# A change to a kernel

A Trainium2 kernel in raw Bass. Each change is traced through the code before it is run; then its result is given, and at the end why.

## The inputs

The reference program's inputs, by name, type and shape:

~~~text
x: float32 [8, 112, 512]
ctx_512: float32 [8, 375, 128]
L0_xattn_Wq: float32 [2048, 512]
L0_xattn_w_kc_q: float32 [16, 128, 384]
L0_xattn_w_kc_kv: float32 [16, 128, 128]
L0_xattn_W_qr: float32 [16, 384, 64]
L0_xattn_W_kr: float32 [16, 128, 64]
L0_xattn_Wo: float32 [512, 2048]
L0_ffn_gate_weight: float32 [8, 512]
L0_ffn_w_gate: float32 [8, 352, 512]
L0_ffn_w_up: float32 [8, 352, 512]
L0_ffn_w_down: float32 [8, 512, 352]
L0_ffn_sw_gate: float32 [704, 512]
L0_ffn_sw_up: float32 [704, 512]
L0_ffn_sw_down: float32 [512, 704]
L1_xattn_Wq: float32 [512, 512]
L1_xattn_Wkv_expand: float32 [1024, 128]
L1_xattn_Wout: float32 [512, 512]
L1_ffn_up_weight: float32 [2048, 512]
L1_ffn_down_weight: float32 [512, 2048]
L1_ffn_up_scale: float32 [2048]
L1_ffn_down_scale: float32 [512]
L1_ffn_output_scale: float32 [1]
L2_xattn_Wq: float32 [2048, 512]
L2_xattn_w_kc_q: float32 [16, 128, 384]
L2_xattn_w_kc_kv: float32 [16, 128, 128]
L2_xattn_W_qr: float32 [16, 384, 64]
L2_xattn_W_kr: float32 [16, 128, 64]
L2_xattn_Wo: float32 [512, 2048]
L2_ffn_weight: float32 [512, 512]
L2_ffn_bias: float32 [512]
L3_xattn_Wq: float32 [2048, 512]
L3_xattn_w_kc_q: float32 [16, 128, 384]
L3_xattn_w_kc_kv: float32 [16, 128, 128]
L3_xattn_W_qr: float32 [16, 384, 64]
L3_xattn_W_kr: float32 [16, 128, 64]
L3_xattn_Wo: float32 [512, 2048]
L3_ffn_gate_w: float32 [512, 16]
L3_ffn_expert_bias: float32 [16]
L3_ffn_shared_gate_w: float32 [512, 256]
L3_ffn_shared_up_w: float32 [512, 256]
L3_ffn_shared_down_w: float32 [256, 512]
L3_ffn_experts_gate_up: float32 [16, 512, 512]
L3_ffn_experts_down: float32 [16, 256, 512]
~~~

## The kernel

This version passes the check below. Parts that the changes do not touch are left out, as marked.

~~~python
from contextlib import ExitStack
import concourse.bass as bass
from concourse import mybir
ALU = mybir.AluOpType
ACT = mybir.ActivationFunctionType
F32 = mybir.dt.float32
AX_X = mybir.AxisListType.X
STAGES = 8
B, S, D = 8, 112, 512
L, DC = 375, 128
T = B * S
P = 128
C = D // P
HALVES = 2
HT = T // HALVES
BH = B // HALVES
KC, KP = 3, L // 3
LE = L + L % 2
HEADS = 16
QC = 3
R = 64
H1, HD1 = 16, 32
EPS = 1e-5
HUGE = 3.0e38
MASKED = -3.0e38
# ... lines 26 to 33 stand in the diff
def slots_of(table, p, a, last):
    def keep(name):
        if name.startswith(FOR_NEXT):
# ... lines 37 to 49 left out
    def __init__(self, names, at, per=0, i=0):
        self.at, self.per, self.i = at, per, i
# ... lines 52 to 84 left out
def build(nc, x_in, ctx_t, ctx_r, tabs_q, tabs_k, tabs_r, mask_in, ident_in,
          latent, gates, bias3, glu_gu, glu_dn, glu_sel, w1q, w1kv, w1o,
          up1, dn1, dn1s, out1s, w2, b2, out):
    GLU_E = [g.shape[2] for g in gates]
    GLU_N = [w.shape[0] for w in glu_gu]
    SGN_N = up1.shape[0]
    ctx = ExitStack()
    with ctx:
        def sb(name, shape, dt=F32):
            return ctx.enter_context(nc.sbuf_tensor(name, shape, dt))
        def sem(name):
            return ctx.enter_context(nc.semaphore(name))
# ... lines 97 to 100 left out
        xn = sb("xn", [P, C, T])
        with nc.sbuf_tensor("sq", [P, C, T], F32) as sq:
            pass
        x_lo = sb("x_lo", [P, C, T], F32R)
        x_hi = sb("x_hi", [P, C, T], F32R)
        xs = [x_hi, x_lo]
        var = sb("var", [S, B])
        nwt = sb("nwt", [S, 3, B])
        rstd = sb("rstd", [S, B])
        half_pow = sb("half_pow", [S, B])
        diag = sb("diag", [S, B, S])
        ident = sb("ident", [P, P])
# ... lines 113 to 122 left out
        gate_w = [sb(f"gate_w{n}", [P, C, e]) for n, e in enumerate(GLU_E)]
# ... lines 124 to 131 left out
        w_qk = sb("w_qk", [R, QC * P + DC])
        w_q = sb("w_q", [P, C, P])
        w_kc = sb("w_kc", [P, QC, P])
        w_vo = sb("w_vo", [P, DC + D])
# ... lines 136 to 140 left out
        wb = sb("wb", [P, DC])
        ww_f = sb("ww_f", [P, QC, DC])
        with ExitStack() as space:
# ... lines 144 to 146 left out
            ww = parts("ww", [P, QC, DC])
# ... lines 148 to 169 left out
        with ExitStack() as space:
# ... lines 171 to 179 left out
            rt = [[sb(f"rt{n}_{k}", [S, B, e]) for k in range(6)] for n, e in enumerate(GLU_E)]
            rs = [[sb(f"rs{n}_{k}", [S, B]) for k in range(5)] for n in range(2)]
        with ExitStack() as space:
            q1 = sb("q1", [P, 2, C, S])
            k1 = sb("k1", [P, 2, C, S])
            v1 = sb("v1", [S, 2, D])
# ... lines 186 to 195 left out
        bank = [ctx.enter_context(nc.psum_tensor(f"bank{n}", [P, 512], F32)) for n in range(8)]
# ... lines 197 to 209 left out
        w2_sum = sem("w2_sum")
        ln_mean = sem("ln_mean")
        ln_centred = sem("ln_centred")
# ... lines 213 to 226 stand in the diff
        x_hi_set, x_split = sem("x_hi_set"), [sem(f"x_split{h}") for h in range(HALVES)]
        qb_hi, qb_split = sem("qb_hi"), [sem(f"qb_split{h}") for h in range(HALVES)]
        kv_hi, kv_split = sem("kv_hi"), sem("kv_split")
# ... lines 230 to 258 left out
        q1_ready, q1_kept = sem("q1_ready"), sem("q1_kept")
# ... lines 260 to 272 left out
        at = 0
        ring_at["lat0"] = at
        at = latent_blocks(ROPE_SLOTS, at)[1]
# ... lines 276 to 280 left out
        at = latent_blocks(FOLD_SLOTS, at)[1]
        ring_at["lat2"] = at
        at = latent_blocks(ROPE_SLOTS, at)[1]
# ... lines 284 to 295 left out
        splits_before = {0: 0, 1: 1, 3: 2, 4: 3, 6: 4, 7: 5}
        def half(h):
            return slice(h * HT, (h + 1) * HT)
        def queries(b):
            return slice(b * S, (b + 1) * S)
        def layer_input_ready(eng, stage):
# ... lines 302 to 312 left out
            elif stage == 6:
                eng.wait_ge(t2_added, HALVES * C)
        @block.sync
        def _(sp):
            sp.dma_start(x[:, :, :], x_in).then_inc(x_loaded, 16)
            sp.dma_start(ident[:, :], ident_in).then_inc(consts_loaded, 16)
            sp.dma_start(rope_q[:, :, :, :], tabs_q).then_inc(consts_loaded, 16)
            def context_loads():
                sp.dma_start(rot_t[0:DC // 2, :, :], ctx_t[DC // 2:DC]).then_inc(ctx_loaded, 16)
                sp.dma_start(rot_t[DC // 2:DC, :, :], ctx_t[0:DC // 2]).then_inc(ctx_loaded, 16)
                sp.dma_start(rope_t[:, :, :], tabs_k).then_inc(ctx_loaded, 16)
                sp.dma_start(kv_t[:, :, 0:L], ctx_t).then_inc(ctx_loaded, 16)
                sp.dma_start(kv_r[:, :, :, :], ctx_r).then_inc(ctx_loaded, 16)
# ... lines 326 to 349 stand in the diff
                def load(i, first):
                    for j in range(2):
                        if not first:
                            sp.wait_ge(gu_split[j], i + r0)
                        sp.dma_start(w_gu[:, j, :, :], glu_gu[n][2 * i + j]).then_inc(gu_in[j], 16)
                    if n or not first:
                        sp.wait_ge(sel_kept, i + g0)
                    sp.dma_start(w_sel[:, :, :], glu_sel[n][i]).then_inc(sel_in, 16)
                    if not first:
                        sp.wait_ge(dn_split, i + r0)
                    sp.dma_start(w_dn[:, :, 0:D], glu_dn[n][i]).then_inc(dn_in, 16)
# ... lines 361 to 363 left out
            def sign_loads():
                def load(i):
                    for j in range(2):
                        sp.wait_ge(gu_split[j], i + rounds_at["sgn"])
                        sp.dma_start(w_gu[:, j, 0:C, :], up1[2 * i + j]).then_inc(up_in[j], 16)
                    sp.wait_ge(dn_split, i + rounds_at["sgn"])
                    sp.dma_start(w_dn[:, :, :], dn1[i]).then_inc(dn1_in, 16)
                with sp.Fori(0, SGN_N // 2) as i:
                    load(i)
            def small_loads():
                sp.dma_start(w2s[:, :, :], w2).then_inc(w2_loaded, 16)
                sp.dma_start(w2b[:, :], b2).then_inc(gates_loaded, 16)
                sp.dma_start(mask[:, :], mask_in).then_inc(mask_loaded, 16)
                for n in range(2):
                    sp.dma_start(gate_w[n][:, :, :], gates[n]).then_inc(gates_loaded, 16)
                sp.dma_start(ebias[:, :], bias3.partition_broadcast(S)).then_inc(gates_loaded, 16)
                sp.dma_start(sdn[:, :], dn1s).then_inc(scales_loaded, 16)
                sp.dma_start(s_out[:, :], out1s.partition_broadcast(P)).then_inc(scales_loaded, 16)
# ... lines 382 to 403 left out
        def _(pe):
            def layer_norm(s):
# ... lines 406 to 408 left out
                for h in range(HALVES):
                    for c in range(C):
                        mm = pe.matmul(bank[h][:, 0:HT], ones[:, :], x[:, c, half(h)], start=(c == 0), stop=(c == C - 1))
                        if s in (2, 4) and h == 0 and c == 0:
                            mm.then_inc(dn_used, 1)
                    mm.then_inc(ln_mean, 1)
                for b in range(B):
# ... lines 416 to 424 stand in the diff
            def ring_bank(ring, name):
                k = ring.bank(name)
# ... lines 427 to 431 left out
            def parts_product(out, ws, xs_, first=True, last=True):
                for k, (w, v) in enumerate(zip(ws, xs_)):
                    for m, (a, b) in enumerate(((0, 0), (0, 1), (1, 0))[:3 if len(w) == 2 else 2]):
# ... lines 435 to 437 left out
            def latent_attention(n, rope, s):
                def head(ring, slots, p, a, last, more):
# ... lines 440 to 442 left out
                    def fold_scores():
                        pe.wait_ge(w_in["w_qk"], 16 * (gp_ + 1))
# ... lines 445 to 449 left out
                    def q(h):
                        if h == 0:
                            pe.wait_ge(q_split, gp_ + 1)
                        if h == 1 and last is None and a is None:
                            pe.wait_ge(x_split[1], C * (splits_before[s] + 1))
                        o = ring_bank(ring, f"q{h}")
                        mms = parts_product(o[:, 0:HT], [[w[:, c, :] for w in ws_q] for c in range(C)],
                                            [[v[:, c, half(h)] for v in xs] for c in range(C)])
                        for k, mm in enumerate(mms):
                            if h == 0 and k == 0:
                                mm.then_inc(w_used["w_qk"], 1)
                            if h == 0 and k == 1:
                                mm.then_inc(w_used["w_kc"], 1)
                        mm.then_inc(ring_ready, 1)
                    def big(name):
                        c, h = "abc".index(name[0]), int(name[1])
                        if c == 0:
                            kept(ring, f"q{h}", name)
                            if h == 0:
                                pe.wait_ge(w_in["w_kc"], 16 * (gp_ + 1))
                        o = ring_bank(ring, name)
                        pe.matmul(o[:, 0:HT], w_kc[:, c, :], q_t[:, half(h)], start=True, stop=True).then_inc(ring_ready, 1)
                    def fold_b():
                        kept(ring, "ww", "wb")
                        pe.wait_ge(w_in["w_kc"], 16 * (gp_ + 1))
                        o = ring_bank(ring, "wb")
# ... lines 476 to 483 stand in the diff
                            kept(ring, "ww", f"p{h}")
                            pe.wait_ge(qb_split[h], QC * (p + ropes_at[n] + 1))
                        else:
                            kept(ring, "wb", f"p{h}")
                            kept(ring, f"q{h}", f"p{h}")
                        o = ring_bank(ring, f"p{h}")
# ... lines 490 to 498 stand in the diff
                    def fold_out(name):
                        if name == "v0":
                            pe.wait_ge(w_in["w_vo"], 16 * (ga + 1))
                        o = ring_bank(ring, name)
                        k, width = int(name[1]), D // outs_of[n]
                        pe.matmul(o[:, 0:width], w_vo[:, 0:DC], w_vo[:, DC + k * width:DC + (k + 1) * width],
                                  start=True, stop=True).then_inc(ring_ready, 1)
                    def project(name, g):
                        m = int(name[1])
                        h, c = m // C, m % C
                        if c == 0:
                            pe.wait_ge(ctx_kept, g * HALVES + h + 1)
# ... lines 511 to 515 left out
                        mms = parts_product(o[:, 0:HT], [[w[:, c * P:(c + 1) * P] for w in vo]], [[v[:, half(h)] for v in ctxs]])
                        for k, mm in enumerate(mms):
                            if m == 1 and k == 0:
                                mm.then_inc(w_used["w_vo"], 1)
# ... lines 520 to 537 left out
                    def scores(b):
# ... lines 539 to 544 left out
                        mms = parts_product(bank[4 + b % 2][0:S, 0:LE], [[v[:, queries(b)] for v in qps]],
# ... lines 546 to 557 left out
                    def values(g, b):
                        if n == 0 and last is None and b == 0:
                            pe.wait_ge(rope_r_step, B + 2)
                        if b % BH == 0 and not (isinstance(g, int) and g + b == 0):
                            pe.wait_ge(ctx_kept, g * HALVES + b // BH)
# ... lines 563 to 581 left out
                pe.wait_ge(x_split[0], C * (splits_before[s] + 1))
                run_latent(pe, table[n], ring_at[f"lat{n}"], head)
            def glu_layer(n, name, s):
# ... lines 585 to 594 stand in the diff
                mm.then_inc(logits_ready, 1)
                def hidden(i, h, j, first):
                    ring = Ring(GLU_HALF, at0 + h * len(GLU_HALF), 2 * len(GLU_HALF), i)
                    if h == 0:
                        pe.wait_ge(gu_split[j], i + r0 + 1)
                        if first:
                            pe.wait_ge(x_split[0], C * (splits_before[s] + 1))
                    elif first and j == 0:
                        pe.wait_ge(x_split[1], C * (splits_before[s] + 1))
                    for k, kind in enumerate("gu"):
                        o = ring_bank(ring, f"{kind}{j}")
                        mms = parts_product(o[:, 0:HT], [[w[:, j, k * C + c, :] for w in ws_gu] for c in range(C)],
# ... lines 607 to 645 left out
            def down(i, h, r0, ws, needs):
# ... lines 647 to 650 left out
                for c in range(C):
                    if not (isinstance(u, int) and u == 0):
                        pe.wait_ge(down_added, C * (u - 1) + c + 1)
                    mms = parts_product(bank[4 + c][:, 0:HT], [[w[:, j, c * P:(c + 1) * P] for w in ws] for j in range(2)],
# ... lines 655 to 661 left out
            def plain_attention(s):
# ... lines 663 to 689 left out
                def values(b, side, r):
                    if r == 0 and not (isinstance(b, int) and b == 0):
                        pe.wait_ge(c1_kept, b)
                    pe.wait_ge(p1_kept, 4 * b + r + 1)
                    for c in range(C):
                        mm = pe.matmul(bank[3][r * HD1:(r + 1) * HD1, c * S:(c + 1) * S],
                                       v1[:, side, c * P + r * HD1:c * P + (r + 1) * HD1],
                                       pt1[:, r % 2, c * S:(c + 1) * S], start=True, stop=True)
                    if r == 3:
                        mm.then_inc(c1_ready, 1)
                def batch(b, side, more):
# ... lines 701 to 713 stand in the diff
                            pe.wait_ge(q1_kept, 3 * b + 4)
                            query(b + 1, 1 - side)
                        if r == 2 and not first:
                            if more:
                                pe.wait_ge(q1_kept, 3 * b + 5)
                            project(b - 1)
                        if r == 3 and more:
                            if first:
                                pe.wait_ge(q1_kept, 3 * b + 5)
# ... lines 723 to 729 left out
                pe.wait_ge(ln_done, HALVES * C * (s + 1))
                pe.wait_ge(w1_loaded, 16 * N_W1)
                key(0, 0)
                pe.wait_ge(q1_kept, 1)
                query(0, 0)
                pe.wait_ge(q1_kept, 2)
# ... lines 736 to 742 left out
            def sign_layer(s):
                r0, at0, N = rounds_at["sgn"], ring_at["sgn"], SGN_N // 2
                pe.wait_ge(ln_done, HALVES * C * (s + 1))
                def hidden(i, h, first):
                    ring = Ring(SIGN_ROUND, at0, 4, i)
                    for j in range(2):
                        if h == 0:
                            pe.wait_ge(gu_split[j], i + r0 + 1)
                            if first and j == 0:
                                pe.wait_ge(x_split[0], C * (splits_before[s] + 1))
                        elif first and j == 0:
                            pe.wait_ge(x_split[1], C * (splits_before[s] + 1))
                        o = ring_bank(ring, f"{h}{j}")
                        mms = parts_product(o[:, 0:HT], [[ws_gu[0][:, j, c, :]] for c in range(C)],
# ... lines 757 to 773 left out
            def ternary_layer(s):
                pe.wait_ge(ln_done, HALVES * C * (s + 1))
# ... lines 776 to 808 left out
        def _(act):
            def squares(s):
                for h in range(HALVES):
                    for c in range(C):
                        act.wait_ge(ln_centred, HALVES * C * s + C * h + c + 1)
                        act.activation(sq[:, c, half(h)], xn[:, c, half(h)], ACT.Square).then_inc(ln_squared, 1)
                for h in range(HALVES if s in splits_before else 0):
                    for c in range(C):
                        act.wait_ge(ln_done, HALVES * C * s + C * h + c + 1)
                        act.activation(x_hi[:, c, half(h)], xn[:, c, half(h)], ACT.Copy).then_inc(x_hi_set, 1)
            def keep(ring, name, out, width):
                act.wait_ge(ring_ready, ring.count(name))
                rows = out.shape[0]
                act.activation(out, bank[ring.bank(name)][0:rows, 0:width], ACT.Copy)\
                   .then_inc(bank_free[ring.bank(name)], 1)
# ... lines 824 to 831 stand in the diff
                    ga = None if a is None else a + n * HEADS
                    gl = None if last is None else last + n * HEADS
                    def high(name, out, width, done):
                        act.wait_ge(ring_ready, ring.count(name))
                        act.activation(out, bank[ring.bank(name)][:, 0:width], ACT.Copy).then_inc(done, 1)
                    def use(name):
                        if name == "ww" and rope:
                            high("ww", ww[0][:, :, :].rearrange("p c d -> p (c d)"), QC * DC, ww_hi)
                        elif name == "ww":
                            keep(ring, "ww", ww_f[:, :, :].rearrange("p c d -> p (c d)"), QC * DC)
# ... lines 842 to 845 left out
                        elif name[0] == "p":
# ... lines 847 to 849 left out
                            act.activation(qps[0][:, half(h)], qp[:, half(h)], ACT.Copy).then_inc(qp_hi, 1)
# ... lines 851 to 854 left out
                    def turned_high(h):
                        for c in range(QC):
                            act.wait_ge(rope_added, 6 * (p + ropes_at[n]) + 3 * h + c + 1)
                            act.activation(qbs[0][:, c, half(h)], qb[:, c, half(h)], ACT.Copy).then_inc(qb_hi, 1)
                    def exponent(b):
                        act.wait_ge(max_ready, ga * B + b + 1)
                        act.activation(probs[:, b % 2, :], bank[4 + b % 2][0:S, 0:L], ACT.Exp, bias=nmax[:, b:b + 1],
                                       scale=1.0, accum_out=psum_e[:, b:b + 1]).then_inc(exp_ready, 1)
# ... lines 863 to 866 left out
                    def high_ctx(g, h):
                        act.wait_ge(ctx_ready, g * HALVES + h + 1)
                        act.activation(ctxs[0][:, half(h)], bank[7][:, 0:HT], ACT.Copy).then_inc(ctx_hi, 1)
                    for b, (before, after) in enumerate(slots):
# ... lines 871 to 877 left out
                        if b == BH + 2 and a is not None:
# ... lines 879 to 884 left out
                            keep_turned(g, behind)
                        for name in after:
# ... lines 887 to 893 stand in the diff
            def early_split(n, j, rg, r0):
                act.wait_ge(gu_in[j], 16 * (rg + 1))
# ... lines 896 to 898 left out
            def keep_selection(i, rg, r0):
                act.wait_ge(sel_in, 16 * (i + rg + 1))
                if not (isinstance(i, int) and i + r0 == 0):
                    act.wait_ge(sel_used, i + r0)
                act.activation(sel[:, :, :], w_sel[:, :, :], ACT.Copy).then_inc(sel_kept, 1)
            def glu_layer(n, name):
                at0, E, N = ring_at[name], GLU_E[n], GLU_N[n] // 2
# ... lines 906 to 909 left out
                if n == 0:
                    act.wait_ge(route_step, 2)
                    act.activation(rt[n][0][:, :, :], rt[n][0][:, :, :], ACT.Exp).then_inc(route_act, 1)
                else:
                    act.wait_ge(logits_ready, 2)
                    act.activation(rt[n][1][:, :, :].rearrange("s b e -> s (b e)"), bank[4][0:S, 0:B * E],
                                   ACT.Sigmoid).then_inc(route_act, 1)
                r0 = rounds_at[name]
                def split_first(i, j):
                    act.wait_ge(gu_in[j], 16 * (i + rg + 1))
                    if not (isinstance(i, int) and i + r0 == 0):
                        act.wait_ge(gu_used[j], i + r0)
                    act.activation(ws_gu[0][:, j, :, :], w_gu[:, j, :, :], ACT.Copy).then_inc(gu_hi[j], 1)
                def split_second(i):
                    act.wait_ge(dn_in, 16 * (i + rg + 1))
                    if not (isinstance(i, int) and i + r0 == 0):
                        act.wait_ge(dn_used, i + r0)
                    act.activation(ws_dn[0][:, :, :], w_dn[:, :, 0:D], ACT.Copy).then_inc(dn_hi, 1)
                def body(i, first, more):
# ... lines 929 to 959 left out
            def plain_attention():
                def keep_part(out, use, rows, width):
                    act.wait_ge(q1_ready, use)
                    act.activation(out, bank[2][0:rows, 0:width], ACT.Copy).then_inc(q1_kept, 1)
                def keep_key(b, side):
                    keep_part(k1[:, side, :, :].rearrange("p c s -> p (c s)"), 3 * b + 1, P, C * S)
                def keep_query(b, side):
                    keep_part(q1[:, side, :, :].rearrange("p c s -> p (c s)"), 3 * b + 2, P, C * S)
                def keep_value(b, side):
                    keep_part(v1[:, side, :], 3 * b + 3, S, D)
# ... lines 970 to 973 left out
                    act.wait_ge(c1_ready, b + 1)
                    act.activation(c1[:, :], bank[3][:, 0:C * S], ACT.Copy).then_inc(c1_kept, 1)
# ... lines 976 to 992 stand in the diff
                            keep_context(b - 1)
                keep_key(0, 0)
                keep_query(0, 0)
                keep_value(0, 0)
# ... lines 997 to 999 left out
            def sign_layer():
# ... lines 1001 to 1005 left out
                def body(i, more):
# ... lines 1007 to 1011 left out
                    for h in range(HALVES):
                        for j in range(2):
                            act.wait_ge(ring_ready, ring.count(f"{h}{j}"))
                            act.activation(hid[:, h, j, :], bank[ring.bank(f"{h}{j}")][:, 0:HT], ACT.Relu,
                                           scale=sup[:, j:j + 1])\
# ... lines 1017 to 1050 left out
            if STAGES > 7:
                squares(7)
                glu_layer(1, "glu1")
# ... lines 1054 to 1066 stand in the diff
                        else:
# ... lines 1068 to 1095 stand in the diff
                def head(ring, slots, p, a, last, more):
                    ga = None if a is None else a + n * HEADS
                    gl = None if last is None else last + n * HEADS
                    def low(name, out, high, width, done, count):
                        k = ring.bank(name)
                        dve.wait_ge(done, count)
                        dve.tensor_tensor(out, bank[k][:, 0:width], high.bitcast(F32), ALU.subtract).then_inc(bank_free[k], 1)
# ... lines 1103 to 1148 left out
                    def low_turned():
                        for c in range(QC):
                            dve.wait_ge(qb_hi, 6 * (p + ropes_at[n]) + 3 + c + 1)
                            dve.tensor_tensor(qbs[1][:, c, half(1)], qb[:, c, half(1)], qbs[0][:, c, half(1)].bitcast(F32),
                                              ALU.subtract).then_inc(qb_split[1], 1)
                    def low_ctx(g, h):
                        dve.wait_ge(ctx_hi, g * HALVES + h + 1)
                        dve.tensor_tensor(ctxs[1][:, half(h)], bank[7][:, 0:HT], ctxs[0][:, half(h)].bitcast(F32),
                                          ALU.subtract).then_inc(ctx_kept, 1)
# ... lines 1158 to 1175 left out
            def route(n):
                E = GLU_E[n]
                done = [route_end[0] if n else 0]
                score, v, one1, one2, left = (rt[n][k] for k in range(1, 6))
                first = rt[n][0]
                m, den = rs[n][0], rs[n][1]
                def step(ins):
                    ins.then_inc(route_step, 1)
                    done[0] += 1
                    dve.wait_ge(route_step, done[0])
                def wide(t):
                    return t[:, :].unsqueeze(2).broadcast_to([S, B, E])
                rev = revio[n][:, :].unsqueeze(1).broadcast_to([S, B, E])
                logits = bank[4][0:S, 0:B * E].rearrange("s (b e) -> s b e", b=B)
                if n == 0:
                    dve.wait_ge(logits_ready, 1)
                    step(dve.tensor_reduce(m[:, :], logits, AX_X, ALU.max))
                    step(dve.tensor_tensor(first[:, :, :], logits, wide(m), ALU.subtract))
                    dve.wait_ge(route_act, 1)
                    step(dve.tensor_reduce(den[:, :], first[:, :, :], AX_X, ALU.add))
                    step(dve.reciprocal(rs[n][2][:, :], den[:, :]))
                    step(dve.tensor_tensor(score[:, :, :], first[:, :, :], wide(rs[n][2]), ALU.mult))
                    pick = score
                else:
                    dve.wait_ge(route_act, 2)
                    step(dve.tensor_tensor(first[:, :, :], score[:, :, :],
                                           ebias[:, :].unsqueeze(1).broadcast_to([S, B, E]), ALU.add))
# ... lines 1203 to 1219 left out
            def glu_layer(n, name):
# ... lines 1221 to 1224 left out
                def rows(i, h):
                    ring = Ring(GLU_HALF, at0 + h * len(GLU_HALF), 2 * len(GLU_HALF), i)
                    for j in range(2):
# ... lines 1228 to 1230 left out
                        dve.tensor_tensor(hid[:, h, j, :], silu[:, j, :], bank[k][:, 0:HT], ALU.mult).then_inc(bank_free[k], 1)
                def body(i, first):
                    rows(i, 0)
                    if first:
                        for k in range(2):
                            dve.wait_ge(comb_hi, 2 * n + k + 1)
                            dve.tensor_tensor(comb_t[LOW:LOW + E1, half(k)], bank[5 + k][0:E1, 0:HT],
                                              comb_t[0:E1, half(k)].bitcast(F32), ALU.subtract).then_inc(comb_kept, 1)
# ... lines 1239 to 1309 left out
            def context_rest():
# ... lines 1311 to 1323 left out
                dve.tensor_tensor(kv_r[:, :, :, :], kv_r[:, :, :, :], rot_r[:, :, :, :], ALU.add).then_inc(rope_r_step, 1)
            def ternary_scale():
# ... lines 1326 to 1329 left out
                dve.tensor_reduce(w2m[:, 0:1], w2p[:, :], AX_X, ALU.add).then_inc(w2_step, 1)
                dve.wait_ge(w2_sum, 1)
                dve.tensor_scalar(w2m[:, 1:2], bank[7][:, 0:1], 1.0 / (D * D), None, ALU.mult).then_inc(w2_step, 1)
                dve.wait_ge(w2_step, 3)
                dve.tensor_scalar(w2m[:, 2:3], w2m[:, 1:2], 1e-10, None, ALU.add).then_inc(w2_step, 1)
# ... lines 1335 to 1356 left out
            if STAGES > 7:
                layer_norm(7)
                glu_layer(1, "glu1")
# ... lines 1360 to 1367 stand in the diff
                    gp.tensor_tensor(x_lo[:, c, half(1)], xn[:, c, half(1)], x_hi[:, c, half(1)].bitcast(F32),
                                     ALU.subtract).then_inc(x_split[1], 1)
            def latent_attention(n, rope):
                def low_query_weights(g):
                    gp.wait_ge(q_hi, g + 1)
                    gp.tensor_tensor(ws_q[1][:, :, :], w_q[:, :, :], ws_q[0][:, :, :].bitcast(F32), ALU.subtract)\
                      .then_inc(q_split, 1)
                def head(ring, slots, p, a, last, more):
# ... lines 1376 to 1381 left out
                    def low_turned(h, chunks):
                        for c in chunks:
                            gp.wait_ge(qb_hi, 6 * (p + ropes_at[n]) + 3 * h + c + 1)
                            gp.tensor_tensor(qbs[1][:, c, half(h)], qb[:, c, half(h)], qbs[0][:, c, half(h)].bitcast(F32),
                                             ALU.subtract).then_inc(qb_split[h], 1)
                    def low_query(h):
                        gp.wait_ge(qp_hi, 2 * (p + n * HEADS) + h + 1)
                        gp.tensor_tensor(qps[1][:, half(h)], qp[:, half(h)], qps[0][:, half(h)].bitcast(F32),
                                         ALU.subtract).then_inc(qp_lo, 1)
                    if p is None:
                        return
                    if rope:
                        for h in range(HALVES):
                            gp.wait_ge(bank_free[ring.bank(f"a{h}")], ring.uses_before(f"a{h}") + 1)
                            add_turned(h, "b", (0, 1))
# ... lines 1397 to 1405 stand in the diff
            def low_first(j, i, rg, r0):
                gp.wait_ge(gu_hi[j], i + rg + 1)
                gp.tensor_tensor(ws_gu[1][:, j, :, :], w_gu[:, j, :, :], ws_gu[0][:, j, :, :].bitcast(F32), ALU.subtract)\
                  .then_inc(gu_split[j], 1)
            def low_rows(i, h, r0):
                for j in range(2):
                    gp.wait_ge(hid_hi, 4 * (i + r0) + 2 * h + j + 1)
                    gp.tensor_tensor(hids[1][:, h, j, :], hid[:, h, j, :], hids[0][:, h, j, :].bitcast(F32),
                                     ALU.subtract).then_inc(hid_ready, 1)
            def glu_layer(n, name):
                at0, N, r0 = ring_at[name], GLU_N[n] // 2, rounds_at[name]
                rg = 0 if n == 0 else GLU_N[0] // 2
                def body(i, more):
                    for h in range(HALVES):
                        ring = Ring(GLU_HALF, at0 + h * len(GLU_HALF), 2 * len(GLU_HALF), i)
                        if h == 1:
                            gp.wait_ge(dn_hi, i + rg + 1)
                            gp.tensor_tensor(ws_dn[1][:, :, :], w_dn[:, :, 0:D], ws_dn[0][:, :, :].bitcast(F32),
                                             ALU.subtract).then_inc(dn_split, 1)
                            if more:
                                low_first(0, i + 1, rg, r0)
                        for j in range(2):
                            for kind in "us":
                                gp.wait_ge(bank_free[ring.bank(f"{kind}{j}")], ring.uses_before(f"{kind}{j}") + 1)
                            gp.tensor_tensor(hid[:, h, j, :], hid[:, h, j, :], share[:, j, :], ALU.mult).then_inc(hid_made, 1)
# ... lines 1431 to 1440 left out
            def plain_attention():
                def raw_batch(b):
                    gp.tensor_copy(raw_b[:, :], raw_s[:, bass.ds(b, 1), :].rearrange("p a s -> p (a s)")).then_inc(raw_b_ready, 1)
                def batch(b, side, more):
                    for r in range(4):
# ... lines 1446 to 1449 left out
                        if r == 0 and more:
                            gp.wait_ge(q1_kept, 3 * b + 3)
# ... lines 1452 to 1606 left out
~~~

## The check

Each version is built for the chip and then run in the instruction-level simulator with its race detector on. The run must end, and the outputs must be finite and agree with the reference within bounds. A version can fail by a data race, a semaphore race, a deadlock, NaN or inf, wrong values, a read of memory that it has not written, or a refusal by the build. The simulator fills memory that was never written with NaN and refuses most reads of bytes that still belong to an earlier tile.

## Change 1, to the kernel above

~~~diff
--- before.py
+++ after.py
@@ -26,8 +26,9 @@
 MAGIC = 12582912.0
 ROPE_SLOTS = [(["ww", "q0"], []), (["q1"], ["a0"]), (["b0"], ["c0"]), (["a1"], ["t4"]),
               (["b1"], ["t5", "t6"]), (["c1"], ["t7", "v0"]), (["p0"], ["o0", "o1"]), (["o2"], ["o3", "p1"])]
-FOLD_SLOTS = [(["ww"], ["q0"]), (["q1"], []), (["wb"], []), (["t4"], ["t5"]),
-              (["p0"], ["t6"]), (["t7"], ["v0", "v1"]), ([], ["o0", "o1"]), (["o2"], ["o3", "p1"])]
+FOLD_SLOTS = [(["ww", "q0"], []), (["q1"], []), (["wb"], []), (["t4"], ["t5"]),
+              (["t6"], ["t7"]), (["v0", "v1"], []), (["p0"], ["o0", "o1"]), (["o2"], ["o3", "p1"])]
+SPLIT_AFTER = 5
 HIGH_AFTER = (4, 6)
 FOR_NEXT = ("ww", "q", "a", "b", "c", "wb", "p")
 FOR_LAST = ("t",)
@@ -213,14 +214,14 @@
         ln_squared = sem("ln_squared")
         ln_summed = sem("ln_summed")
         ln_var = sem("ln_var")
-        ln_step = sem("ln_step")
+        ln_step = [sem(f"ln_step{h}") for h in range(HALVES)]
         ln_pow = sem("ln_pow")
         ln_spread = sem("ln_spread")
         ln_done = sem("ln_done")
         ring_ready = sem("ring_ready")
         bank_free = [sem(f"bank_free{n}") for n in range(NBANK)]
         w_in = {k: sem(f"{k}_in") for k in ("w_qk", "w_q", "w_kc", "w_vo")}
-        w_used = {k: sem(f"{k}_used") for k in ("w_qk", "w_q", "w_kc", "w_vo")}
+        w_used = {k: sem(f"{k}_used") for k in ("w_qk", "w_kc", "w_vo")}
         q_hi, q_split = sem("q_hi"), sem("q_split")
         qp_lo = sem("qp_lo")
         ww_hi, qp_hi, vo_hi, ctx_hi = sem("ww_hi"), sem("qp_hi"), sem("vo_hi"), sem("ctx_hi")
@@ -326,24 +327,34 @@
                 sp.dma_start(rope_r[:, :, :, :], tabs_r).then_inc(ctx_loaded, 16)
             def latent_loads(n):
                 w = latent[n]
-                def load(h, g):
-                    if n or not isinstance(g, int):
+                def query_loads(h, g):
+                    if n or not isinstance(g, int) or g:
                         sp.wait_ge(w_used["w_qk"], g)
                     sp.dma_start(w_qk[:, :], w["qk"][h]).then_inc(w_in["w_qk"], 16)
-                    if n or not isinstance(g, int):
+                    if n or not isinstance(g, int) or g:
                         sp.wait_ge(q_split, g)
                     sp.dma_start(w_q[:, :, :], w["q"][h]).then_inc(w_in["w_q"], 16)
-                    if isinstance(h, int) and n == 0:
-                        context_loads()
-                        small_loads()
+                def fold_load(h, g):
                     sp.wait_ge(w_used["w_kc"], g + 1)
                     sp.dma_start(w_kc[:, :, :], w["kc"][h]).then_inc(w_in["w_kc"], 16)
-                    if n or not isinstance(g, int):
+                def output_load(h, g):
+                    if n or not isinstance(g, int) or g:
                         sp.wait_ge(w_used["w_vo"], g)
                     sp.dma_start(w_vo[:, :], w["vo"][h]).then_inc(w_in["w_vo"], 16)
-                load(0, n * HEADS)
-                with sp.Fori(1, HEADS) as h:
-                    load(h, h + n * HEADS)
+                at = n * HEADS
+                query_loads(0, at)
+                if n == 0:
+                    context_loads()
+                    small_loads()
+                fold_load(0, at)
+                query_loads(1, at + 1)
+                output_load(0, at)
+                with sp.Fori(1, HEADS - 1) as h:
+                    fold_load(h, h + at)
+                    query_loads(h + 1, h + at + 1)
+                    output_load(h, h + at)
+                fold_load(HEADS - 1, at + HEADS - 1)
+                output_load(HEADS - 1, at + HEADS - 1)
             def glu_loads(n, name):
                 r0 = rounds_at[name]
                 g0 = 0 if n == 0 else GLU_N[0] // 2
@@ -416,9 +427,10 @@
                     if b % BH == 0:
                         pe.wait_ge(ln_summed, 6 * s + 3 * (b // BH + 1))
                     mm = pe.matmul(bank[2][0:S, b:b + 1], sq[:, 0, queries(b)], ones[:, 0:1], start=True, stop=True)
-                mm.then_inc(ln_var, 1)
-                pe.wait_ge(ln_step, 6 * s + 6)
+                    if b % BH == BH - 1:
+                        mm.then_inc(ln_var, 1)
                 for h in range(HALVES):
+                    pe.wait_ge(ln_step[h], 6 * s + 6)
                     pe.matmul(bank[3 + h][:, 0:HT], one[0:S, :],
                               diag[:, h * BH:(h + 1) * BH, :].rearrange("s b t -> s (b t)"),
                               start=True, stop=True).then_inc(ln_spread, 1)
@@ -476,8 +488,6 @@
                         for c in range(QC):
                             mm = pe.matmul(o[:, 0:DC], w_kc[:, c, :], ww_f[:, c, :], start=(c == 0),
                                            stop=(c == QC - 1))
-                            if c == 0:
-                                mm.then_inc(w_used["w_q"], 1)
                         mm.then_inc(ring_ready, 1)
                     def folded_query(h):
                         if rope:
@@ -490,9 +500,8 @@
                         if rope:
                             mms = parts_product(o[:, 0:HT], [[w[:, c, :] for w in ww] for c in range(QC)],
                                                 [[v[:, c, half(h)] for v in qbs] for c in range(QC)])
-                            for k, mm in enumerate(mms):
-                                if h == 0 and k == 0:
-                                    mm.then_inc(w_used["w_q"], 1)
+                            for mm in mms:
+                                pass
                         else:
                             mm = pe.matmul(o[:, 0:HT], wb[:, :], q_t[:, half(h)], start=True, stop=True)
                         mm.then_inc(ring_ready, 1)
@@ -585,10 +594,11 @@
                 r0, at0, E = rounds_at[name], ring_at[name], GLU_E[n]
                 rg = 0 if n == 0 else GLU_N[0] // 2
                 N = GLU_N[n] // 2
-                pe.wait_ge(ln_done, HALVES * C * (s + 1))
                 if n == 0:
                     pe.wait_ge(gates_loaded, 16 * 4)
                 for b in range(B):
+                    if b % BH == 0:
+                        pe.wait_ge(ln_done, HALVES * C * s + C * (b // BH + 1))
                     for c in range(C):
                         mm = pe.matmul(bank[4][0:S, b * E:(b + 1) * E], xn[:, c, queries(b)], gate_w[n][:, c, :],
                                        start=(c == 0), stop=(c == C - 1))
@@ -701,13 +711,15 @@
                     first = isinstance(b, int) and b == 0
                     for r in range(4):
                         if r == 0:
-                            pe.wait_ge(q1_kept, 3 * b + 3)
+                            pe.wait_ge(q1_kept, 3 * b + 2)
                         if not first:
                             pe.wait_ge(s1_masked, 4 * b + r - 3)
                         for c in range(C):
                             mm = pe.matmul(bank[4 + r][0:S, c * S:(c + 1) * S], q1[r * HD1:(r + 1) * HD1, side, c, :],
                                            k1[r * HD1:(r + 1) * HD1, side, c, :], start=True, stop=True)
                         mm.then_inc(s1_ready, 1)
+                        if r == 0:
+                            pe.wait_ge(q1_kept, 3 * b + 3)
                         if r == 0 and more:
                             key(b + 1, 1 - side)
                         if r == 1 and more:
@@ -824,8 +836,6 @@
             def latent_attention(n, rope):
                 def split_query_weights(g, p):
                     act.wait_ge(w_in["w_q"], 16 * (g + 1))
-                    if not (isinstance(g, int) and g == 0):
-                        act.wait_ge(w_used["w_q"], g)
                     act.activation(ws_q[0][:, :, :], w_q[:, :, :], ACT.Copy).then_inc(q_hi, 1)
                 def head(ring, slots, p, a, last, more):
                     gp_ = None if p is None else p + n * HEADS
@@ -887,7 +897,7 @@
                             use(name)
                         if p is not None and rope and b in HIGH_AFTER:
                             turned_high(HIGH_AFTER.index(b))
-                        if more and b == 6:
+                        if more and b == SPLIT_AFTER:
                             split_query_weights(gp_ + 1, p)
                 split_query_weights(n * HEADS, 0)
                 run_latent(act, table[n], ring_at[f"lat{n}"], head)
@@ -976,17 +986,17 @@
                 def batch(b, side, more):
                     first = isinstance(b, int) and b == 0
                     for r in range(4):
+                        if more and r == 0:
+                            keep_key(b + 1, 1 - side)
+                        if more and r == 3:
+                            keep_value(b + 1, 1 - side)
                         act.wait_ge(s1_max, 4 * b + r + 1)
                         for c in range(C):
                             ins = act.activation(s1[:, r, c * S:(c + 1) * S], s1[:, r, c * S:(c + 1) * S], ACT.Exp,
                                                  bias=m1[:, r, c:c + 1], scale=1.0, accum_out=z1[:, r, c:c + 1])
                         ins.then_inc(s1_exp, 1)
-                        if more and r == 0:
-                            keep_key(b + 1, 1 - side)
                         if more and r == 1:
                             keep_query(b + 1, 1 - side)
-                        if more and r == 3:
-                            keep_value(b + 1, 1 - side)
                         if not (first and r == 0):
                             keep_turned(4 * b + r - 1, (r - 1) % 4)
                         if r == 1 and not first:
@@ -1054,13 +1064,13 @@
         @block.vector
         def _(dve):
             def layer_norm(s):
-                n0 = 6 * s
                 layer_input_ready(dve, s)
-                for h in range(HALVES):
+                def centre(h):
                     dve.wait_ge(ln_mean, HALVES * s + h + 1)
                     for c in range(C):
                         dve.tensor_tensor(xn[:, c, half(h)], x[:, c, half(h)], bank[h][:, 0:HT], ALU.subtract)\
                            .then_inc(ln_centred, 1)
+                def add_squares(h):
                     for k, (to, c) in enumerate(((0, 1), (2, 3), (0, 2))):
                         if k < 2:
                             dve.wait_ge(ln_squared, HALVES * C * s + C * h + c + 1)
@@ -1068,28 +1078,46 @@
                             dve.wait_ge(ln_summed, 6 * s + 3 * h + k)
                         dve.tensor_tensor(sq[:, to, half(h)], sq[:, to, half(h)], sq[:, c, half(h)], ALU.add)\
                            .then_inc(ln_summed, 1)
-                dve.wait_ge(ln_var, s + 1)
-                dve.tensor_scalar(var[:, :], bank[2][0:S, 0:B], EPS, None, ALU.add).then_inc(ln_step, 1)
-                dve.wait_ge(ln_pow, s + 1)
-                dve.tensor_tensor(nwt[:, 1, :], nwt[:, 0, :], nwt[:, 0, :], ALU.mult).then_inc(ln_step, 1)
-                dve.wait_ge(ln_step, n0 + 2)
-                dve.tensor_tensor(nwt[:, 1, :], nwt[:, 1, :], var[:, :], ALU.mult).then_inc(ln_step, 1)
-                dve.wait_ge(ln_step, n0 + 3)
-                dve.tensor_scalar(nwt[:, 2, :], nwt[:, 1, :], -0.5, 1.5, ALU.mult, ALU.add).then_inc(ln_step, 1)
-                dve.wait_ge(ln_step, n0 + 4)
-                dve.tensor_tensor(rstd[:, :], nwt[:, 0, :], nwt[:, 2, :], ALU.mult).then_inc(ln_step, 1)
-                dve.wait_ge(ln_step, n0 + 5)
-                dve.tensor_tensor(diag[:, :, :], ident[0:S, 0:S].unsqueeze(1).broadcast_to([S, B, S]),
-                                  rstd[:, :].unsqueeze(2).broadcast_to([S, B, S]), ALU.mult).then_inc(ln_step, 1)
-                for h in range(HALVES):
+                def guard(h):
+                    dve.wait_ge(ln_var, HALVES * s + h + 1)
+                    bs = slice(h * BH, (h + 1) * BH)
+                    dve.tensor_scalar(var[:, bs], bank[2][0:S, bs], EPS, None, ALU.add).then_inc(ln_step[h], 1)
+                def deviation(h):
+                    n0, done = 6 * s, ln_step[h]
+                    bs = slice(h * BH, (h + 1) * BH)
+                    dve.wait_ge(ln_pow, HALVES * s + h + 1)
+                    dve.tensor_tensor(nwt[:, 1, bs], nwt[:, 0, bs], nwt[:, 0, bs], ALU.mult).then_inc(done, 1)
+                    dve.wait_ge(done, n0 + 2)
+                    dve.tensor_tensor(nwt[:, 1, bs], nwt[:, 1, bs], var[:, bs], ALU.mult).then_inc(done, 1)
+                    dve.wait_ge(done, n0 + 3)
+                    dve.tensor_scalar(nwt[:, 2, bs], nwt[:, 1, bs], -0.5, 1.5, ALU.mult, ALU.add).then_inc(done, 1)
+                    dve.wait_ge(done, n0 + 4)
+                    dve.tensor_tensor(rstd[:, bs], nwt[:, 0, bs], nwt[:, 2, bs], ALU.mult).then_inc(done, 1)
+                    dve.wait_ge(done, n0 + 5)
+                    dve.tensor_tensor(diag[:, bs, :], ident[0:S, 0:S].unsqueeze(1).broadcast_to([S, BH, S]),
+                                      rstd[:, bs].unsqueeze(2).broadcast_to([S, BH, S]), ALU.mult).then_inc(done, 1)
+                def scale(h):
                     dve.wait_ge(ln_spread, HALVES * s + h + 1)
                     for c in range(C):
                         dve.tensor_tensor(xn[:, c, half(h)], xn[:, c, half(h)], bank[3 + h][:, 0:HT], ALU.mult)\
                            .then_inc(ln_done, 1)
-                for c in range(C if s in splits_before else 0):
-                    dve.wait_ge(x_hi_set, HALVES * C * splits_before[s] + c + 1)
-                    dve.tensor_tensor(x_lo[:, c, half(0)], xn[:, c, half(0)], x_hi[:, c, half(0)].bitcast(F32),
-                                      ALU.subtract).then_inc(x_split[0], 1)
+                def low_part():
+                    for c in range(C):
+                        dve.wait_ge(x_hi_set, HALVES * C * splits_before[s] + c + 1)
+                        dve.tensor_tensor(x_lo[:, c, half(0)], xn[:, c, half(0)], x_hi[:, c, half(0)].bitcast(F32),
+                                          ALU.subtract).then_inc(x_split[0], 1)
+                centre(0)
+                add_squares(0)
+                centre(1)
+                guard(0)
+                add_squares(1)
+                deviation(0)
+                guard(1)
+                scale(0)
+                deviation(1)
+                if s in splits_before:
+                    low_part()
+                scale(1)
             def add_to_x(h, c, psum):
                 return dve.tensor_tensor(x[:, c, half(h)], x[:, c, half(h)], psum, ALU.add)
             def latent_attention(n, rope):
@@ -1360,8 +1388,10 @@
         @block.gpsimd
         def _(gp):
             def power(s):
-                gp.wait_ge(ln_step, 6 * s + 1)
-                gp.tensor_tensor(nwt[:, 0, :], var[:, :], half_pow[:, :], ALU.pow).then_inc(ln_pow, 1)
+                for h in range(HALVES):
+                    bs = slice(h * BH, (h + 1) * BH)
+                    gp.wait_ge(ln_step[h], 6 * s + 1)
+                    gp.tensor_tensor(nwt[:, 0, bs], var[:, bs], half_pow[:, bs], ALU.pow).then_inc(ln_pow, 1)
             def low_x(s):
                 for c in range(C):
                     gp.wait_ge(x_hi_set, HALVES * C * splits_before[s] + C + c + 1)
@@ -1397,9 +1427,9 @@
                             add_turned(h, "c", (2,))
                             if h == 0:
                                 low_turned(h, (0, 1, 2))
-                    low_query(0)
                     if more:
                         low_query_weights(p + n * HEADS + 1)
+                    low_query(0)
                     low_query(1)
                 low_query_weights(n * HEADS)
                 run_latent(gp, table[n], ring_at[f"lat{n}"], head)
~~~

### Trace

1. The hunks in order.
- `FOLD_SLOTS` is reordered; `SPLIT_AFTER = 5` is new.
- `ln_step` becomes two semaphores; `w_used["w_q"]` is dropped.
- SP: `load` is split into `query_loads`, `fold_load` and `output_load`, with query weights one head ahead (`w_qk`, `w_q`, `w_kc`, `w_vo`).
- PE `layer_norm`: `ln_var` rises once per half on `bank[2]`; the `ln_step[h]` wait is per half.
- PE `fold_b` and `folded_query`: the `w_used["w_q"]` increments are removed.
- PE `glu_layer`: the `ln_done` wait is per half (`xn`, `bank[4]`).
- PE `batch`: the `q1_kept` wait is split in two.
- ACT `split_query_weights`: the `w_used["w_q"]` wait is removed (`ws_q[0]`); the call moves to slot 5.
- ACT `batch`: `keep_key` and `keep_value` move ahead of the Exp.
- DVE `layer_norm`: cut into per-half pieces and interleaved (`xn`, `sq`, `var`, `nwt`, `rstd`, `diag`, banks 0 to 4).
- GpSimd `power`: per half. GpSimd `head`: `low_query_weights` moves before `low_query(0)`.

2. Semaphore counts in the layer norm, with BH = 4, HT = 448, C = 4. `ln_step[h]` gets one increment from `guard(h)` and five from `deviation(h)`, six per stage. For s = 0, GpSimd waits for 1, the chain for 2 to 5, PE for 6; for s = 7 the values are 43 and 48. `ln_var` and `ln_pow` rise twice per stage, matching `HALVES * s + h + 1`. `ln_summed` still rises 1 to 3 for half 0 and 4 to 6 for half 1. Each has one incrementing engine.

3. Can the new DVE order deadlock? `guard(0)` needs `ln_var` 1, which PE gives after b = 3, behind `ln_summed >= 3` from `add_squares(0)`, already issued. `guard(1)` needs `ln_summed >= 6` from `add_squares(1)`, also earlier. `scale(0)` needs the h = 0 spread matmul, behind `ln_step[0] >= 6` from `deviation(0)`. `low_part` needs `x_hi_set` 1 to 4; ACT finishes all eight squares (`ln_centred` 8, from `centre(1)`) and then waits `ln_done` 1 to 4 from `scale(0)`. GpSimd's `power` h = 1 needs `guard(1)`, which precedes `deviation(1)`. No cycle forms.

4. `bank[2]` in the layer norm. PE writes `bank[2][0:S, b:b + 1]` for b = 0 to 7. DVE reads `bank[2][0:S, bs]`. In the passing code one read followed `ln_var >= s + 1`, given after all eight matmuls.

5. The new code for s = 0. PE: wait `ln_summed >= 3`, matmuls b = 0 to 3, `ln_var` = 1; wait `ln_summed >= 6`, matmuls b = 4 to 7, `ln_var` = 2. DVE `guard(0)` waits `ln_var >= 1` and reads columns 0:4 on partitions 0 to 111. The b = 4 to 7 matmuls write columns 4 to 7 on the same partitions, the same bank and the same four quadrants. The Trainium skill, "PSUM — Partial Sum Buffer", states that a TensorE write and a VectorE read in one bank and quadrant collide even at disjoint columns, so the guard has to be by bank.

6. Is the `guard(0)` read ordered before the b = 4 write? The only wait in front of b = 4 is `pe.wait_ge(ln_summed, 6 * s + 3 * (b // BH + 1))`, value 6. That increment sits on the third add of `add_squares(1)`, which comes after `guard(0)` in DVE program order. Nothing on this path waits on `ln_step[0]`: `add_squares(1)` waits `ln_squared` 6 and 8 and `ln_summed` 5; PE meets `ln_step[0]` only after b = 7. So the link rests on the DVE queue. The same page gives the VectorE queue as strict FIFO and says engine-attached increments fire on completion. It states completion in program order for matmuls only. Three adds lie between, and the third starts only after `dve.wait_ge(ln_summed, 5)`, that is, after a later-issued add has completed. On a FIFO engine that puts the small read well ahead. This stays open as a moderate risk of a reported bank conflict.

7. The second access, `guard(1)`, follows `ln_var >= 2`, after the last write to `bank[2]`. Spread matmuls go to banks 3 and 4, read by `scale(h)` behind `ln_spread`; h = 1 writes `bank[4]` while `scale(0)` reads `bank[3]`, different banks. `diag[:, bs, :]` halves are disjoint, each closed by `ln_step[h] >= 6s + 6`. `nwt[:, 0, bs]` is read behind `ln_pow`; `var[:, bs]` is read in `deviation(h)` behind `done >= n0 + 2`.

8. PE `glu_layer`. At b = 0 the wait is `ln_done >= 8s + 4`, then matmuls write `bank[4][0:S, 0:E]`. `bank[4]` is `bank[3 + h]` for h = 1. PE wrote the spread for half 1 there at the end of its `layer_norm`, and DVE reads `bank[4][:, 0:HT]` in `scale(1)`, which gives `ln_done` 8s + 5 to 8s + 8. The removed line `pe.wait_ge(ln_done, HALVES * C * (s + 1))` waited for 8s + 8.

9. Does another line hold b = 0 until `scale(1)` has read? For the first GLU layer, s = 1 (the stage after the first latent attention, by `splits_before`; s = 7 pairs with `glu_layer(1, "glu1")`). The printed waits are `gates_loaded >= 64` and `ln_done >= 12`. The value 12 is reached by `scale(0)`, before `deviation(1)`. PE itself passes `ln_step[1] >= 12`, issues the h = 1 spread matmul into `bank[4][:, 0:448]`, and goes straight on, since `ln_done >= 12` already holds. The gate matmuls for b = 0 to 3 then write columns 0 to 4E of `bank[4]`, inside 0:448. DVE meanwhile runs `low_part` and then `scale(1)`, which waits only `ln_spread >= 4`. The write of logits and the four reads of the spread share bytes and nothing orders them. The driver lines between PE's `layer_norm` and `glu_layer` are left out; the hunk header shows the removed wait was the first one in the function. On the likely schedule the logits overwrite the spread before `scale(1)` reads it. The same recurs at s = 7 with `ln_done >= 60`.

10. SP loads. For n = 0: `query_loads(1, 1)` waits `w_used["w_qk"] >= 1` and `q_split >= 1`; `fold_load(0, 0)` before it waits `w_used["w_kc"] >= 1`, both given in `q(0)` of head 0. The loop covers h = 1 to 14, the tail h = 15; each buffer gets 16 loads. `output_load(0)` stands behind `query_loads(1)`, which depends only on head 0's first slot.

11. `ws_q[0]` without `w_used["w_q"]`. ACT writes it at slot 5; PE reads it in `q0` and `q1`, slots 0 and 1. ACT's uses of later ring names wait `ring_ready`, and matmuls complete in order, so `q1` is finished. `ws_q[1]` is now written before `low_query(0)`, behind `q_hi >= g + 1`, which carries that order. The ring bank mapping for the new `FOLD_SLOTS` is left out.

12. Plain attention. Scores at r = 0 need key and query, `q1_kept >= 3b + 2`; `key(b + 1)` reuses `bank[2]` behind `3 * b + 3`. ACT `keep_key(b + 1)` waits `q1_ready >= 3b + 4`, given after the r = 0 scores with no need of that Exp. The PE place of the value product at r = 3 is partly left out.

13. Weighing. Step 6 is met first in time but is covered by DVE queue order in practice. Step 9 is an unordered write against a read of the same `bank[4]` bytes, present on every schedule from the first GLU layer. Wrong values would follow, but the race detector should report the access first. The forecast is a data race on PSUM.

Verdict before the run: it fails with a data race (chance of passing: 5 in 100).

### Result

The version failed with a data race.

~~~text
PsumBankConflict: PSUM bank conflict (core 0): DVE READ(bank4) and the earlier PE WRITE(bank4) both use PSUM bank 4, partitions 0-31, and nothing orders them: the earlier instruction is PE instruction #2407 and engine DVE is only synchronized with PE instructions through #2405.
Prior Instruction I-1303 :  PE Matmult out=[dt.float32@bank4_set:[[512, 112], [1, 8]]] in=[dt.float32@gate_w0_set+8:[[32, 128], [1, 8]], dt.float32@xn_set+896:[[3584, 128], [1, 112]]] start_tensor_calc=False stop_tensor_calc=False tile_size=(128, 128) tile_position=(0, 0) 
Current Instruction I-7640 : DVE TensorTensor wait:S[ln_spread]>=4 out=[dt.float32@xn_set+448:[[3584, 128], [1, 448]]] in=[dt.float32@xn_set+448:[[3584, 128], [1, 448]], dt.float32@bank4_set:[[512, 128], [1, 448]]] op=AluOpType.mult  update:S[ln_done]++1
~~~

## Trying a fix

Step 9 found it: `ln_spread >= 4` marks `scale(1)` at s = 1, reading 448 columns of `bank[4]`. PE #2407 writes eight logit columns for b = 0, c = 1, and DVE is synchronized only through PE #2405. PE needs `ln_done` 16 before its first logit; the half-stage value 12 is the fault.

~~~diff
--- before.py
+++ after.py
@@ -597,7 +597,6 @@
                 if n == 0:
                     pe.wait_ge(gates_loaded, 16 * 4)
+                pe.wait_ge(ln_done, HALVES * C * (s + 1))
                 for b in range(B):
-                    if b % BH == 0:
-                        pe.wait_ge(ln_done, HALVES * C * s + C * (b // BH + 1))
                     for c in range(C):
                         mm = pe.matmul(bank[4][0:S, b * E:(b + 1) * E], xn[:, c, queries(b)], gate_w[n][:, c, :],
~~~

The eighth `ln_done` increment of a stage completes the last `scale(1)` read, so no logit reaches `bank[4]` before it, at s = 1 or s = 7. DVE reaches `scale(1)` without needing logits, so no cycle forms, and no count changes. The per-half layer norm, slots and loads stay. The remaining risk is a second fault hidden behind this one, most likely in the reordered fold slots or plain attention, whose ring lines are partly left out. Chance of passing: 77 in 100.

The patched version passed the check.

The run confirms that restoring the full-stage `ln_done` wait leaves no fault that the check reports; the patched version was not run on a chip. The patch cures the conflict, since while the logits use `bank[4]`, every read in `scale(1)` must finish first. It gives up one part of the change: half 0 gate matmuls no longer start before half 1 is scaled. The passing run does not prove the other hunks one by one.

## Why change 1 failed

The rule that decides the case comes from the Trainium skill, "PSUM — Partial Sum Buffer": PSUM has to be guarded by semaphore per bank and quadrant. The removed wait at the head of PE `glu_layer` supplied that order, because its count included the four `scale(1)` products.

A chip would be harmed: that page reports `PSUM_COLLISION` and wrong reads for overlap, and by the code the logits of b = 0 to 3 can overwrite columns 0 to 31 of the spread before they are read.

The trace in hindsight. Steps 8 and 9 decided it, and both hold: `bank[4]` serves the h = 1 spread and the logits, and the half-stage count comes from `scale(0)`.

The step 6 pair, `guard(0)` reading `bank[2]` against the b = 4 matmul, also stands in the patched version. The checker did not report it in either run: DVE queue order and `ln_summed >= 6s + 6` link the two. The failing run stopped at s = 1, so it did not show the recurrence at s = 7. Step 9 inferred s = 1 and the PE driver order from left-out lines, and `ln_spread >= 4` in the message bears out s = 1. Steps 11 and 12 also rested on left-out lines.

To carry over. When a wait before matmuls is lowered to a per-half count, list every instruction the old count covered and check whether any of them reads or writes, from another engine, a PSUM bank and quadrant that those matmuls write, and whether another wait still orders the two, not only whether the matmul inputs are ready.
